# A change to a kernel

A Trainium2 kernel in raw Bass. Each change is traced through the code before it is run; then its result is given, and at the end why.

## The inputs

From the reference program:

~~~python
kernel_name = 'mk_adaln_d1_jaxref_r4_c97d4c'
~~~

The reference program's inputs, by name, type and shape:

~~~text
L0_attn_x: float32 [2, 2048, 256]
L0_attn_rms_mix_w: float32 [256]
L0_attn_rms_ffn_w: float32 [256]
L0_attn_Wg: float32 [256, 256]
L0_attn_bg: float32 [256]
L0_attn_Wv: float32 [256, 256]
L0_attn_bv: float32 [256]
L0_attn_Wd: float32 [256, 256]
L0_attn_bd: float32 [256]
L0_attn_W_gate: float32 [768, 256]
L0_attn_W_up: float32 [768, 256]
L0_attn_W_out: float32 [256, 768]
L0_ffn_router_w: float32 [256, 8]
L0_ffn_w1: float32 [8, 256, 704]
L0_ffn_v1: float32 [8, 256, 704]
L0_ffn_w2: float32 [8, 704, 256]
L0_ffn_bias: float32 [256]
L0_c: float32 [2, 256]
L0_wmod: float32 [256, 1536]
~~~

## The kernel

This version passes the check below. Parts that the changes do not touch are left out, as marked.

~~~python
from contextlib import ExitStack
import numpy as np
import concourse.bass as bass
from concourse import mybir
P = 128
B, S, D = 2, 2048, 256
T = B * S
KD = D // P
BLK = 512
TPB = BLK // P
NBLK = T // BLK
FA = 768
KFA = FA // P
# ... lines 14 to 19 stand in the diff
ROWS = E * REGION + P
MOE_TILES = (TOPK * T + E * (P - 1)) // P
SLOTS = 4
W13, W2 = KD * 2 * F, KF * D
EXPW = W13 + W2
EPS_LN, EPS_RMS = 1e-5, 1e-6
ALU = mybir.AluOpType
ACT = mybir.ActivationFunctionType
AX = mybir.AxisListType
F32, F32R = mybir.dt.float32, mybir.dt.float32r
BF16, I32, U32 = mybir.dt.bfloat16, mybir.dt.int32, mybir.dt.uint32
C_ID, C_TRI, C_IOTA, C_OFF, C_TOK, C_PAD = 0, P, 2 * P, 2 * P + TPB * E, 2 * P + TPB * E + E, 2 * P + TPB * E + E + B * TPB
C_TILE = C_PAD + 1
C_BUF = C_TILE + 1
C_N = C_BUF + E
V_BIAS, V_MIX, V_FFN, V_N = 0, 3 * KD, 4 * KD, 5 * KD
TAB_EXPERT, TAB_ROW, TAB_SPLIT, TAB_LOAD, TAB_BEFORE, TAB_BUF, TAB_N = 0, 1, 2, 3, 4, 5, 6
M_S1, M_A1, M_S2, M_A2, M_GBB, M_N = 0, 1, 2, 3, 4, 5
def constants():
    c = np.zeros((P, C_N), np.float32)
    p = np.arange(P)
    c[:, C_ID:C_ID + P] = np.eye(P)
# ... lines 42 to 49 left out
    c[:, C_BUF:C_BUF + E] = np.arange(E) % 2 * EXPW
# ... lines 51 to 59 left out
def ring_plan(banks):
    order = []
    for r in range(NBLK + 2):
        if r < NBLK:
# ... lines 64 to 66 left out
        if 1 <= r <= NBLK:
            order += [("gu", r - 1, k) for k in range(2 * KFA)]
    return {u: (n % banks, order[n - banks] if n >= banks else None) for n, u in enumerate(order)}
def adaln_moe_kernel(nc, x, gvd_t, gu_t, out_t, vecs, cond_t, wmod, bias, router, w13, w2, consts, out):
# ... lines 71 to 75 left out
    def at(name, shape, dt, offset=None):
        size = int(np.prod(shape[1:])) * (2 if dt == BF16 else 4)
        if offset is None:
            offset = place[0]
            place[0] = (offset + size + 31) // 32 * 32
        return nc.alloc_sbuf_tensor_at(name, shape, dt, offset=offset)
    with ctx:
        def sem(name):
            return ctx.enter_context(nc.semaphore(name))
        raw = at("raw", [P, 2 * EXPW], F32, base)
        keep = ((C_N + B * 2 * D + P + E + ROW + 2) * 4 + 6 * 32 + 31) // 32 * 32
        top_at = nc.sbuf_usable_end // 32 * 32 - keep
        place[0] = top_at
        cn = at("cn", [P, C_N], F32)
        gates = at("gates", [P, B, 2, D], F32)
        tab = at("tab", [P, P], I32)
        counts_i = at("counts_i", [P, E], I32)
        pad_rows = at("pad_rows", [P, ROW], F32)
        g_mark = at("g_mark", [P, 1], F32)
        place[0] = base + 2 * EXPW * 4
        w_moe_hi, w_moe_lo = (at(f"w_moe_{s}", [P, 2 * EXPW], F32R) for s in ("hi", "lo"))
        x_moe = at("x_moe", [P, SLOTS, ROW], F32)
# ... lines 98 to 104 stand in the diff
        assert place[0] <= top_at
        place[0] = base
        gvd_raw = at("gvd_raw", [P, KD, 3 * D], F32)
        assert place[0] <= base + EXPW * 4
        place[0] = base + EXPW * 4
        gvd_hi, gvd_lo = (at(f"gvd_{s}", [P, KD, 3 * D], F32R) for s in ("hi", "lo"))
        gu_hi, gu_lo = (at(f"gu_{s}", [P, KD, 2 * FA], F32R) for s in ("hi", "lo"))
        out_hi, out_lo = (at(f"out_{s}", [P, KFA, D], F32R) for s in ("hi", "lo"))
        hid_at = place[0]
        hid_hi, hid_lo = (at(f"hid_{s}", [P, KFA, BLK], F32R) for s in ("hi", "lo"))
        gu_raw = at("gu_raw", [P, KD, 2 * FA], F32, hid_at)
        wmod_sb = at("wmod_sb", [P, KD, 6 * D], F32, hid_at + KD * 2 * FA * 4)
        out_raw = at("out_raw", [P, KFA * D], F32, base + KD * 3 * D * 4)
        assert hid_at + 2 * KD * 2 * FA * 4 <= place[0]
        xnT_hi, xnT_lo = (at(f"xnT_{s}", [P, KD, BLK], F32R) for s in ("hi", "lo"))
        xn2T_hi, xn2T_lo = (at(f"xn2T_{s}", [P, KD, BLK], F32R) for s in ("hi", "lo"))
        mod = at("mod", [P, B, M_N, D], F32)
        x_sb = at("x_sb", [P, TPB, D], F32)
        x_again = at("x_again", [P, TPB, D], F32)
        h_sb = at("h_sb", [P, 2, TPB, D], F32)
        xa_sb = at("xa_sb", [P, 2, TPB, D], F32)
# ... lines 126 to 187 left out
        step_e = at("step_e", [P, E], F32)
        passed = at("passed", [P, E], F32)
        jump = at("jump", [P, E], F32)
        turn_mark = at("turn_mark", [P, 1], F32)
        tcol = at("tcol", [P, 2], F32)
        tcol2 = at("tcol2", [P, TAB_N], F32)
        meets, to_split, to_load, load_to = (at(n, [P, E], F32) for n in ("meets", "to_split", "to_load", "load_to"))
        assert place[0] <= top_at
        ident = cn[:, C_ID:C_ID + P]
        ps = ctx.enter_context(nc.psum_tensor("ps", [P, 8, BLK], F32))
        tp = [ps[:, RING, :], ps[:, RING + 1, :]]
        rt = ps[:, RING + 2, :]
        logits = rt[:, 0:TPB * E].rearrange("p (i e) -> p i e", e=E)
        ranks = rt[:, 64:64 + TPB * E].rearrange("p (i e) -> p i e", e=E)
        total = rt[:, 128:128 + E]
        routed = nc.dram_tensor("routed", [ROWS, ROW], F32, kind="Internal").ap()
        xf = x.rearrange("b s d -> (b s) d")
        consts_in, mod_in, raw_in = sem("consts_in"), sem("mod_in"), [sem(f"raw_in{n}") for n in range(3)]
        small_ready = sem("small_ready")
        cond_sig, cond_act, cond_rep = sem("cond_sig"), sem("cond_act"), sem("cond_rep")
        mod_mm, mod_rows = sem("mod_mm"), sem("mod_rows")
# ... lines 209 to 215 stand in the diff
        ssq_r, ms_r, rms_r, xn_r = sem("ssq_r"), sem("ms_r"), sem("rms_r"), sem("xn_r")
        xnT_t, xnT_h, xnT_l = sem("xnT_t"), sem("xnT_h"), sem("xnT_l")
        gvd_mm, gvd_act = sem("gvd_mm"), sem("gvd_act")
        xs_r, dec_r, scanned, carried = sem("xs_r"), sem("dec_r"), sem("scanned"), sem("carried")
        sT_t, xa_r = sem("sT_t"), sem("xa_r")
        ssq2_r, ms2_r, rms2_r, xn2_r = sem("ssq2_r"), sem("ms2_r"), sem("rms2_r"), sem("xn2_r")
        xn2T_t, xn2T_h, xn2T_l = sem("xn2T_t"), sem("xn2T_h"), sem("xn2T_l")
        gu_mm = sem("gu_mm")
        sig_r, gg_r, hf_r, hid_h, hid_l = (sem(n) for n in ("sig_r", "gg_r", "hf_r", "hid_h", "hid_l"))
        out_mm, xo_r = sem("out_mm"), sem("xo_r")
        x_again_in = sem("x_again_in")
        xg_r, x1_r = sem("xg_r"), sem("x1_r")
        bn2, aggr2, var_eps2, rstd2_r = sem("bn2"), sem("aggr2"), sem("var_eps2"), sem("rstd2_r")
        xh2, h2_scaled, h2_ready = sem("xh2"), sem("h2_scaled"), sem("h2_ready")
        base_r, base_out = sem("base_r"), sem("base_out")
        hT_t, hT_c = sem("hT_t"), sem("hT_c")
        logit_mm, z_r, exp_r, rank_mm = sem("logit_mm"), sem("z_r"), sem("exp_r"), sem("rank_mm")
        route, chosen_r, slots_r = sem("route"), sem("chosen_r"), sem("slots_r")
        scattered = [sem("scattered0"), sem("scattered1")]
        total_mm, tabs, tab_t, tab_ready = (sem(n) for n in ("total_mm", "tabs", "tab_t", "tab_ready"))
# ... lines 236 to 242 stand in the diff
            return ps[:, ring[kind, q.n, k][0], :]
        def wait_bank(eng, kind, q, k):
            last = ring[kind, q.n, k][1]
            if last is None:
                return
            lk, ln, i = last
            lq = q.near(ln - q.n)
            if lk == "gu":
                eng.wait_ge((gg_r, hf_r)[i % 2], lq.v * KFA + i // 2 + 1)
            else:
                eng.wait_ge(freed[lk][0], lq.v * freed[lk][1] + i + 1)
        def load_expert(eng, e, buf):
            def halves(ap):
                return ap if isinstance(e, int) else ap.rearrange("e a b -> (e a) b")
            o = buf * EXPW if isinstance(buf, int) else buf
            a = w13[e] if isinstance(e, int) else halves(w13)[bass.ds(e * D, D), :]
            b = w2[e] if isinstance(e, int) else halves(w2)[bass.ds(e * F, F), :]
            eng.dma_start(raw[:, bass.ds(o, W13)].rearrange("p (k n) -> p k n", k=KD),
# ... lines 261 to 273 stand in the diff
            act.activation(w_moe_hi[:, bass.ds(buf + W13, W2)], raw[:, bass.ds(buf + W13, W2)], ACT.Copy).then_inc(we_hi, 1)
        def split_w13_lo(v, e, buf, t=None):
            for n, (o, size) in enumerate(PIECES[:2]):
                v.wait_ge(we_hi, e * 3 + n + 1)
                w = bass.ds(buf + o, size)
                i = v.tensor_tensor(w_moe_lo[:, w], raw[:, w], f32(w_moe_hi[:, w]), ALU.subtract)
            i.then_inc(w13_lo, 1)
        def split_w2_lo(g, e, buf, t=None):
            g.wait_ge(we_hi, e * 3 + 3)
            if t is not None:
                g.wait_ge(we_hi, 3)
# ... lines 285 to 295 stand in the diff
            eng.tensor_tensor(hid_lo[:, m, :], hf_sb[:, m % 2, :], f32(hid_hi[:, m, :]), ALU.subtract).then_inc(hid_l, 1)
        def pad_experts(eng, experts):
            eng.wait_ge(counted, 1)
            for e in experts:
                n = eng.value_load(counts_i[0:1, e:e + 1], min_val=0, max_val=T)
                eng.dma_start(routed[bass.ds(n + e * REGION, P), :], pad_rows[:]).then_inc(pads_out, 16)
        def mark(g):
            g.tensor_tensor(g_mark[:], cn[:, 0:1], cn[:, 0:1], ALU.add)
        MOD_UNITS = [(0, 0), (1, 0), (0, 1), (0, 2), (1, 1), (1, 2)]
        def mod_ps(b, n):
            return ps[:, 3 * b + n // 2, (n % 2) * D:(n % 2 + 1) * D]
        def f32(ap):
            return ap.bitcast(F32)
        def body(step, stages):
            for r in range(-1, 3):
                step(r, None)
            with stages.Fori(0, 2, 1) as turn:
                step(3, turn)
                step(4, turn)
            for r in range(7, NBLK + 3):
                step(r, None)
        block = ctx.enter_context(nc.Block())
        @block.sync
        def _(sp):
            def load_x(q):
                if q.n >= 1:
                    sp.wait_ge(xh, q.v)
                sp.dma_start(x_sb[:], xf[bass.ds(q.half * BLK + q.par * S, BLK), :]
                             .rearrange("(i p) d -> p i d", p=P)).then_inc(x_in, 16)
            def load_x_again(q):
                if q.n >= 1:
                    sp.wait_ge(base_out, q.v * 16)
                sp.dma_start(x_again[:], xf[bass.ds(q.half * BLK + q.par * S, BLK), :]
                             .rearrange("(i p) d -> p i d", p=P)).then_inc(x_again_in, 16)
            sp.dma_start(ct[:], cond_t).then_inc(mod_in, 16)
            sp.dma_start(wmod_sb[:], wmod.rearrange("(k p) n -> p k n", p=P)).then_inc(mod_in, 16)
            sp.dma_start(cn[:], consts).then_inc(consts_in, 16)
            sp.dma_start(vec[:], vecs).then_inc(consts_in, 16)
            sp.dma_start(bias_row[:], bias.partition_broadcast(P)).then_inc(consts_in, 16)
            sp.dma_start(rw_sb[:], router).then_inc(consts_in, 16)
            load_x(Block512(0))
            sp.dma_start(gvd_raw[:], gvd_t.rearrange("(k p) n -> p k n", p=P)).then_inc(raw_in[0], 16)
            sp.dma_start(gu_raw[:], gu_t.rearrange("(k p) n -> p k n", p=P)).then_inc(raw_in[1], 16)
            sp.dma_start(out_raw[:].rearrange("p (k n) -> p k n", k=KFA),
                         out_t.rearrange("(k p) n -> p k n", p=P)).then_inc(raw_in[2], 16)
            def step(r, turn):
                q = Block512(r, turn)
                if 1 <= r + 1 < NBLK:
                    load_x(q.near(1))
                if r == 2:
                    sp.wait_ge(w_lo[0], 1)
                    sp.wait_ge(w_lo[2], 1)
                    load_expert(sp, 0, 0)
                if 2 <= r < NBLK + 2:
# ... lines 350 to 356 stand in the diff
            sp.wait_ge(base_out, NBLK * 16)
            sp.wait_ge(pads_out, E * 16)
        @block.tensor
        def _(pe):
            def three(dst, a_hi, a_lo, b_hi, b_lo, first, last):
                pe.matmul(dst, a_hi, b_hi, start=first, stop=False)
                pe.matmul(dst, a_lo, b_hi, start=False, stop=False)
                return pe.matmul(dst, a_hi, b_lo, start=False, stop=last)
            pe.wait_ge(mod_in, 32)
            pe.wait_ge(cond_rep, 1)
            for b, n in MOD_UNITS:
                for k in range(KD):
                    mm = pe.matmul(ps[:, 3 * b + n, :], ct_rep[:, k * B + b, :],
                                   wmod_sb[:, k, n * BLK:(n + 1) * BLK], start=(k == 0), stop=(k == KD - 1))
                mm.then_inc(mod_mm, 1)
            def xn_transposes(q):
                pe.wait_ge(xn_r, q.v + 1)
                for c in range(KD):
                    if q.n >= 4:
                        pe.wait_ge(hT_c, (q.v - 4) * KD + c + 1)
                    elif q.n >= 2:
# ... lines 378 to 380 left out
                    for i in range(TPB):
                        mm = pe.transpose(tp[c][:, i * P:(i + 1) * P], xn_sb[:, i, c * P:(c + 1) * P], ident)
                    mm.then_inc(xnT_t, 1)
            def gvd(q, units):
                for n in units:
# ... lines 386 to 390 left out
                    for k in range(KD):
                        mm = three(bank("gvd", q, n), gvd_hi[:, k, w], gvd_lo[:, k, w],
                                   xnT_hi[:, k, :], xnT_lo[:, k, :], k == 0, k == KD - 1)
                    mm.then_inc(gvd_mm, 1)
            def state_transposes(q):
                pe.wait_ge(carried, (q.v + 1) * KD)
                for u in range(2):
                    if q.n + 1 < NBLK:
# ... lines 399 to 401 left out
                    for i in range(2):
                        for c in range(KD):
                            t = (2 * u + i) * P
                            mm = pe.transpose(tp[u][:, i * D + c * P:i * D + (c + 1) * P],
                                              sg_sb[:, c, t:t + P], ident)
                    mm.then_inc(sT_t, 1)
            def xn2_transposes(q):
                pe.wait_ge(xn2_r, q.v + 1)
                for c in range(KD):
                    pe.wait_ge(xa_r, q.v * 2 + c + 1)
                    for i in range(TPB):
                        mm = pe.transpose(tp[c][:, i * P:(i + 1) * P], xn_sb[:, i, c * P:(c + 1) * P], ident)
                    mm.then_inc(xn2T_t, 1)
            def gate_up(q, m):
                if m == 0:
                    pe.wait_ge(xn2T_l, (q.v + 1) * KD)
                for j in range(2):
# ... lines 419 to 421 left out
                    for k in range(KD):
                        mm = three(bank("gu", q, n), gu_hi[:, k, w], gu_lo[:, k, w],
                                   xn2T_hi[:, k, :], xn2T_lo[:, k, :], k == 0, k == KD - 1)
                    mm.then_inc(gu_mm, 1)
            def ffn_out(q, u):
# ... lines 427 to 429 left out
                for i in range(2):
                    t = slice((2 * u + i) * P, (2 * u + i + 1) * P)
                    for k in range(KFA):
                        mm = three(bank("out", q, u)[:, i * D:(i + 1) * D], hid_hi[:, k, t], hid_lo[:, k, t],
                                   out_hi[:, k, :], out_lo[:, k, :], k == 0, k == KFA - 1)
                mm.then_inc(out_mm, 1)
            def h2_transposes(q):
                pe.wait_ge(h2_ready, q.v + 1)
                for c in range(KD):
                    if q.n + 2 < NBLK:
# ... lines 440 to 442 left out
                    for i in range(TPB):
                        mm = pe.transpose(tp[c][:, i * P:(i + 1) * P], rows[:, q.par, i, c * P:(c + 1) * P], ident)
                    mm.then_inc(hT_t, 1)
            def router_logits(q):
                pe.wait_ge(hT_c, (q.v + 1) * KD)
                pe.wait_ge(slots_r, q.v + 1)
                for i in range(TPB):
                    for k in range(KD):
                        mm = pe.matmul(logits[:, i, :], hT_sb[:, k, i * P:(i + 1) * P], rw_sb[:, k, :],
                                       start=(k == 0), stop=(k == KD - 1))
                mm.then_inc(logit_mm, 1)
            def rank_tokens(q):
                pe.wait_ge(chosen_r, q.v + 1)
                for i in range(TPB):
# ... lines 457 to 459 left out
                    mm = pe.matmul(ranks[:, i, :], ones[:], seen_b[:], start=False, stop=True)
                mm.then_inc(rank_mm, 1)
            def step(r, turn):
# ... lines 463 to 469 left out
                if 0 <= r < NBLK:
# ... lines 471 to 473 left out
                if 0 <= r < NBLK:
# ... lines 475 to 477 left out
                if 0 <= r < NBLK:
                    gvd(q, [4, 5])
                if 2 <= r < NBLK + 2:
# ... lines 481 to 483 left out
                if r + 1 < NBLK:
# ... lines 485 to 487 left out
                if 2 <= r < NBLK + 2:
# ... lines 489 to 491 left out
                for m in range(KFA):
                    if m == 1 and 0 <= r < NBLK:
                        state_transposes(q)
                    if m == 4 and 0 <= r < NBLK:
                        xn2_transposes(q)
                    if 1 <= r <= NBLK:
# ... lines 498 to 500 left out
            pe.wait_ge(slots_r, NBLK + 1)
# ... lines 502 to 505 left out
        def _(act):
# ... lines 507 to 549 left out
            def store_base(q):
                act.wait_ge(base_r, q.v + 1)
                act.dma_start(out[bass.ds(q.half * BLK + q.par * S, BLK), :]
# ... lines 553 to 574 left out
            def xn2(q):
                act.wait_ge(rms2_r, q.v + 1)
                act.wait_ge(xnT_t, (q.v + 2) * KD if q.n + 1 < NBLK else NBLK * KD)
# ... lines 578 to 591 left out
            def hidden_hi(q, m):
                act.wait_ge(hf_r, q.v * KFA + m + 1)
                if m == 0 and q.n >= 1:
                    act.wait_ge(out_mm, q.v * 2)
                act.activation(hid_hi[:, m, :], hf_sb[:, m % 2, :], ACT.Copy).then_inc(hid_h, 1)
            def h2_copy(q):
                for c in range(KD):
                    act.wait_ge(hT_t, q.v * KD + c + 1)
                    if c == 0:
                        act.wait_ge(slots_r, q.v + 1)
                    act.activation(hT_sb[:, c, :], tp[c], ACT.Copy).then_inc(hT_c, 1)
            def router_exp(q):
                act.wait_ge(z_r, q.v + 1)
                act.activation(ee[:], zz[:], ACT.Exp).then_inc(exp_r, 1)
            def step(r, turn):
                q = Block512(r, turn)
                nxt, routing, ffn = q.near(1), q.near(-3), q.near(-1)
                gvd_on, ffn_on = 0 <= r < NBLK, 1 <= r <= NBLK
                if r == -1:
                    split_gvd()
                if gvd_on:
# ... lines 613 to 619 stand in the diff
                    h2_copy(routing)
                if gvd_on:
                    gvd_activations(q, [2])
                if r >= 3:
                    store_base(routing)
                if r == NBLK + 2:
                    split_w13_hi(act, 1, EXPW)
                    split_w2_hi(act, 1, EXPW)
                if r >= 3:
                    router_exp(routing)
                if r + 1 < NBLK:
                    front(nxt)
                if gvd_on:
                    gvd_activations(q, [3, 4, 5])
                if r + 1 < NBLK:
                    xn(nxt)
                if r == -1:
                    copy_rows()
                if r + 1 < NBLK:
                    xn_hi(nxt)
                if r == -1:
# ... lines 641 to 657 left out
        def _(v):
# ... lines 659 to 680 left out
            v.tensor_tensor(ct_sig[:], ct[:], ct_sig[:], ALU.mult).then_inc(cond_act, 1)
# ... lines 682 to 694 left out
            def gate_rows():
# ... lines 696 to 698 left out
                v.scalar_tensor_tensor(gf, g_raw[:], -1.0, g_raw[:], ALU.mult, ALU.max).then_inc(mod_rows, 1)
                v.tensor_scalar(g_raw[:], g_raw[:], 0.0, 2.0, ALU.is_ge, ALU.mult).then_inc(mod_rows, 1)
# ... lines 701 to 703 left out
                v.scalar_tensor_tensor(gf, g_raw[:], -1.0, gf, ALU.add, ALU.mult).then_inc(mod_rows, 1)
                v.wait_ge(mod_rows, 7)
                for b in range(B):
                    i = v.tensor_tensor(mod[:, b, M_GBB, :], gates[:, b, 1, :], bias_row[:], ALU.mult)
                i.then_inc(mod_rows, 1)
            def split_gvd():
                v.wait_ge(w_hi[0], 1)
                for k in range(KD):
                    i = v.scalar_tensor_tensor(gvd_lo[:, k, :], gvd_raw[:, k, :], vec[:, V_MIX + k:V_MIX + k + 1],
                                               f32(gvd_hi[:, k, :]), ALU.mult, ALU.subtract)
# ... lines 714 to 722 left out
            def front_centre(q):
                v.wait_ge(x_in, (q.v + 1) * 16)
                layer_norm_stats(q, x_sb, stats, mv, bn, aggr)
                for i in range(TPB):
                    a = v.scalar_tensor_tensor(h_sb[:, q.par, i, :], x_sb[:, i, :], mv[:, i, 0:1],
                                               mod[:, q.par, M_A1, :], ALU.subtract, ALU.mult)
                a.then_inc(xh, 1)
            def front_scale(q):
                v.wait_ge(rstd_r, q.v + 1)
                v.wait_ge(xh, q.v + 1)
                for i in range(TPB):
                    a = v.scalar_tensor_tensor(h_sb[:, q.par, i, :], h_sb[:, q.par, i, :], rstd[:, i:i + 1],
                                               mod[:, q.par, M_S1, :], ALU.mult, ALU.add)
                a.then_inc(h_ready, 1)
            def xn_lo(q):
                for c in range(KD):
                    v.wait_ge(xnT_h, q.v * KD + c + 1)
                    v.tensor_tensor(xnT_lo[:, c, :], tp[c], f32(xnT_hi[:, c, :]), ALU.subtract).then_inc(xnT_l, 1)
            def scan(q, c):
                v.wait_ge(gvd_act, q.v * 3 * KD + 3 * c + 3)
                v.tensor_scalar(dec_sb[:, c, :], dec_sb[:, c, :], 0.998, 0.001, ALU.mult, ALU.add).then_inc(dec_r, 1)
# ... lines 744 to 747 left out
                v.tensor_tensor_scan(sg_sb[:, c, :], dec_sb[:, c, :], tv_sb[:, c, :], carry[:, q.par, c:c + 1],
                                     ALU.mult, ALU.add).then_inc(scanned, 1)
# ... lines 750 to 759 left out
            def xn2_lo(q):
                for c in range(KD):
                    v.wait_ge(xn2T_h, q.v * KD + c + 1)
                    v.tensor_tensor(xn2T_lo[:, c, :], tp[c], f32(xn2T_hi[:, c, :]), ALU.subtract).then_inc(xn2T_l, 1)
            def hidden(q, m):
                v.wait_ge(sig_r, q.v * KFA + m + 1)
                v.tensor_tensor(gg_sb[:, m % 2, :], bank("gu", q, 2 * m), sig_sb[:, m % 2, :], ALU.mult).then_inc(gg_r, 1)
# ... lines 767 to 770 left out
                v.tensor_tensor(hf_sb[:, m % 2, :], bank("gu", q, 2 * m + 1), gg_sb[:, m % 2, :], ALU.mult).then_inc(hf_r, 1)
# ... lines 772 to 778 left out
            def gate_xo(q):
                v.wait_ge(xo_r, (q.v + 1) * 2)
                v.tensor_tensor(xo_sb[:], xo_sb[:], gates[:, q.par, 0, :].unsqueeze(1).to_broadcast([P, TPB, D]),
                                ALU.mult).then_inc(xg_r, 1)
            def norm2_centre(q):
# ... lines 784 to 786 left out
                for i in range(TPB):
                    a = v.scalar_tensor_tensor(rows[:, q.par, i, 0:D], x_again[:, i, :], mv2[:, i, 0:1],
                                               mod[:, q.par, M_A2, :], ALU.subtract, ALU.mult)
                a.then_inc(xh2, 1)
            def norm2_scale(q):
                v.wait_ge(rstd2_r, q.v + 1)
                v.wait_ge(xh2, q.v + 1)
                for i in range(TPB):
                    a = v.scalar_tensor_tensor(rows[:, q.par, i, 0:D], rows[:, q.par, i, 0:D], rstd2[:, i:i + 1],
                                               mod[:, q.par, M_S2, :], ALU.mult, ALU.add)
                a.then_inc(h2_ready, 1)
            ROUTE = 11
            def softmax_start(q):
# ... lines 800 to 802 left out
                v.tensor_tensor(zz[:], logits, mx[:].unsqueeze(2).to_broadcast([P, TPB, E]), ALU.subtract).then_inc(z_r, 1)
            def top2(q):
# ... lines 805 to 808 left out
                link(v.tensor_tensor(pp[:], ee[:], mx[:].unsqueeze(2).to_broadcast([P, TPB, E]), ALU.mult))
# ... lines 810 to 823 left out
                v.tensor_tensor(rows[:, q.par, :, D:D + E], chosen[:], pp[:], ALU.mult).then_inc(chosen_r, 1)
            SLOT = 5
            def slots(q):
# ... lines 827 to 829 left out
                for k in range(2):
                    i = v.tensor_tensor(pos_k[:, k], pos[:], hot[:, k], ALU.mult)
# ... lines 832 to 838 left out
            def step(r, turn):
                q = Block512(r, turn)
                nxt, routing, adding, ffn = q.near(1), q.near(-3), q.near(-2), q.near(-1)
                gvd_on, add_on, ffn_on, route_on = 0 <= r < NBLK, 2 <= r < NBLK + 2, 1 <= r <= NBLK, r >= 3
# ... lines 843 to 847 left out
                if r + 1 < NBLK:
                    front_centre(nxt)
                if r == NBLK + 2:
                    split_w13_lo(v, 0, 0)
                if r + 1 < NBLK:
# ... lines 853 to 863 left out
                    add_ffn(adding, 0)
                if r == -1:
                    first_rows(1)
                    last_rows()
                    split_gvd()
                if r + 1 < NBLK:
                    xn_lo(nxt)
                if route_on:
                    slots(routing)
                if add_on:
                    add_ffn(adding, 1)
                    gate_xo(adding)
                if ffn_on:
                    hidden(ffn, 0)
                if gvd_on:
                    add_state(q)
                if r == 0:
                    gate_rows()
                if ffn_on:
                    hidden(ffn, 1)
                if add_on:
# ... lines 885 to 894 stand in the diff
                    hidden(ffn, 3)
                if ffn_on:
                    hidden(ffn, 4)
                    hidden(ffn, 5)
                if gvd_on:
                    xn2_lo(q)
                if ffn_on:
                    hidden_lo(v, ffn, 5)
            body(step, v)
            v.wait_ge(total_mm, 1)
            link = chain(tabs, 0)
            link(v.tensor_copy(counts[:], total))
            v.tensor_copy(counts_i[:], counts[:]).then_inc(counted, 1)
            link(v.tensor_scalar(tiles_f[:], counts[:], 1.0, float(P - 1), ALU.max, ALU.add))
            link(v.tensor_copy(tiles_i[:], tiles_f[:]))
            link(v.tensor_scalar(tiles_i[:], tiles_i[:], P.bit_length() - 1, None, ALU.logical_shift_right))
            link(v.tensor_copy(tiles_f[:], tiles_i[:]))
            v.tensor_tensor_scan(tiles_end[:], ones_f[:], tiles_f[:], 0.0, ALU.mult, ALU.add)
            link(v.tensor_scalar(step_e[:], tiles_f[:], -float(P), float(REGION), ALU.mult, ALU.add))
            v.tensor_scalar(meets[:], tiles_end[:], cn[:, C_TILE:C_TILE + 1], None, ALU.is_equal)
            link(v.tensor_scalar(passed[:], tiles_end[:], cn[:, C_TILE:C_TILE + 1], None, ALU.is_le))
            v.tensor_reduce(tcol2[:, TAB_EXPERT:TAB_EXPERT + 1], passed[:, 0:E - 1], AX.X, ALU.add)
            v.scalar_tensor_tensor(to_split[:], cn[:, C_IOTA:C_IOTA + E], 2.0, meets[:], ALU.add, ALU.mult)
            v.scalar_tensor_tensor(to_load[:], cn[:, C_IOTA:C_IOTA + E], 4.0, meets[:], ALU.add, ALU.mult)
            v.tensor_tensor(load_to[:], cn[:, C_BUF:C_BUF + E], meets[:], ALU.mult)
            link(v.tensor_tensor(jump[:], passed[:], step_e[:], ALU.mult))
# ... lines 921 to 925 left out
            link(v.scalar_tensor_tensor(tcol[:, 1:2], cn[:, C_TILE:C_TILE + 1], float(P), tcol[:, 1:2],
                                        ALU.mult, ALU.add))
# ... lines 928 to 930 left out
            split_w13_lo(v, 1, EXPW)
        @block.gpsimd
        def _(g):
# ... lines 934 to 952 left out
            def split_gu():
                g.wait_ge(w_hi[1], 1)
                g.tensor_tensor(gu_lo[:], gu_raw[:], f32(gu_hi[:]), ALU.subtract).then_inc(w_lo[1], 1)
            def split_out():
                g.wait_ge(w_hi[2], 1)
                g.tensor_tensor(out_lo[:].rearrange("p k n -> p (k n)"), out_raw[:],
                                f32(out_hi[:].rearrange("p k n -> p (k n)")), ALU.subtract).then_inc(w_lo[2], 1)
            def gated_value(q, c):
                g.wait_ge(gvd_act, q.v * 3 * KD + 3 * c + 2)
                g.tensor_tensor(tv_sb[:, c, :], sg_sb[:, c, :], tv_sb[:, c, :], ALU.mult).then_inc(xs_r, 1)
# ... lines 963 to 975 left out
            def scatter(q, tiles_of):
# ... lines 977 to 979 left out
                for i in tiles_of:
                    for k in range(2):
                        g.indirect_dma_start(routed, bass.IndirectOffsetOnAxis(ap=slot_i[:, q.par, k, i:i + 1], axis=0),
                                             rows[:, q.par, i, :], None)\
                            .then_inc(scattered[q.par], 16)
            def step(r, turn):
                q = Block512(r, turn)
                nxt, routing, adding, ffn = q.near(1), q.near(-3), q.near(-2), q.near(-1)
                gvd_on, add_on, ffn_on, route_on = 0 <= r < NBLK, 2 <= r < NBLK + 2, 1 <= r <= NBLK, r >= 3
                if r + 1 < NBLK:
# ... lines 990 to 992 left out
                if r + 1 < NBLK:
# ... lines 994 to 998 left out
                if r == NBLK + 2:
                    for e in range(2):
                        split_w2_lo(g, e, e * EXPW)
# ... lines 1002 to 1010 left out
                    norm2(adding)
                if ffn_on:
                    hidden_lo(g, ffn, 1)
                if ffn_on:
                    hidden_lo(g, ffn, 2)
                if route_on:
                    scatter(routing, [2])
                if ffn_on:
                    hidden_lo(g, ffn, 3)
                if r == 1:
                    split_out()
                if r == 2:
                    g.wait_ge(mod_rows, 8)
                if add_on:
                    result_base(adding)
                if ffn_on:
                    hidden_lo(g, ffn, 4)
                if route_on:
                    scatter(routing, [3])
            g.wait_ge(small_ready, 3)
            g.dma_start(routed[E * REGION:ROWS, :], pad_rows[:]).then_inc(scattered[0], 16)
            g.dma_start(out[T:T + P, :], pad_rows[:, 0:D]).then_inc(scattered[1], 16)
            body(step, g)
        rows_in = [sem(f"rows_in{n}") for n in range(SLOTS)]
        xT_t, xT_h, xT_l, a_mm, b_mm, gelu_r, hid_r = (sem(n) for n in ("xT_t", "xT_h", "xT_l", "a_mm", "b_mm", "gelu_r", "hid_r"))
        hidT_t, hidT_h, hidT_l, y_r = (sem(n) for n in ("hidT_t", "hidT_h", "hidT_l", "y_r"))
        gate_steps, gates_r, y_sum, added = sem("gate_steps"), sem("gates_r"), sem("y_sum"), sem("added")
        PS_Y, PS_HT, PS_XT = 4, 5, 7
        y_ps, xT_ps = ps[:, PS_Y, 0:D], ps[:, PS_XT, 0:KD * P]
        hidT_ps = ps[:, PS_HT:PS_HT + 2, :].rearrange("p a n -> p (a n)")[:, 0:KF * P]
        class Tile:
            def __init__(self, n, turn=None):
                self.n, self.turn, self.par, self.slot = n, turn, n % 2, n % SLOTS
                self.v = n if turn is None else turn * SLOTS + n
                self.round = n // SLOTS if turn is None else turn + n // SLOTS
            def near(self, d):
                return Tile(self.n + d, self.turn)
        ALONE = 3
        def tiles(engine, first, step, last):
            engine.wait_ge(tab_ready, 1)
            first(Tile(0))
            for n in range(1, ALONE):
                step(Tile(n))
            with engine.Fori(0, (MOE_TILES - ALONE) // SLOTS, 1) as turn:
                for n in range(ALONE, ALONE + SLOTS):
                    step(Tile(n, turn))
            last(Tile(MOE_TILES - 1))
        assert (MOE_TILES - ALONE) % SLOTS == 0
        def entry(eng, which, t, top):
            return eng.value_load(tab[which:which + 1, bass.ds(t.v, 1)], min_val=0, max_val=top)
        def split_behind(eng, e, t, split):
            with eng.If(e > 0):
                split(eng, e, (e & 1) * EXPW, t)
        def to_be_split(eng, t):
            return entry(eng, TAB_SPLIT, t, E - 1)
        @block.sync
        def _(sp):
            def load_rows(t):
                row = entry(sp, TAB_ROW, t, E * REGION)
                if t.n >= SLOTS:
                    sp.wait_ge(xT_t, t.v - SLOTS + 1)
                    sp.wait_ge(gates_r, t.v - SLOTS + 1)
                sp.dma_start(x_moe[:, t.slot, :], routed[bass.ds(row, P), :]).then_inc(rows_in[t.slot], 16)
            def load_behind(t):
                e = entry(sp, TAB_LOAD, t, E - 1)
                with sp.If(e > 0):
                    load_weights(sp, entry(sp, TAB_BEFORE, t, E - 2), e, entry(sp, TAB_BUF, t, EXPW))
            sp.wait_ge(tab_ready, 1)
            for b in range(2):
                sp.wait_ge(scattered[b], NBLK // 2 * 32 * TPB + 16)
# ... lines 1081 to 1091 left out
        def _(pe):
            def three(dst, a_hi, a_lo, b_hi, b_lo, first, last):
                pe.matmul(dst, a_hi, b_hi, start=first, stop=False)
                pe.matmul(dst, a_lo, b_hi, start=False, stop=False)
                return pe.matmul(dst, a_hi, b_lo, start=False, stop=last)
            def x_transposes(t):
                pe.wait_ge(rows_in[t.slot], t.round * 16 + 16)
                if t.n >= 1:
                    pe.wait_ge(xT_l, t.v)
                for k in range(KD):
                    mm = pe.transpose(xT_ps[:, k * P:(k + 1) * P], x_moe[:, t.slot, k * P:(k + 1) * P], ident)
                mm.then_inc(xT_t, 1)
            def first_products(t, e):
                pe.wait_ge(w13_lo, e + 1)
                pe.wait_ge(xT_l, t.v + 1)
                for n in range(4):
                    if t.n >= 1 and n == 0:
                        pe.wait_ge(gelu_r, t.v)
                    if t.n >= 1 and n == 2:
                        pe.wait_ge(hid_r, t.v)
                    for k in range(KD):
                        w = bass.ds((e & 1) * EXPW + (k * 2 * F + n * FH), FH)
                        mm = three(ps[:, n, 0:FH], xT_moe_hi[:, t.par, k, :], xT_moe_lo[:, t.par, k, :],
                                   w_moe_hi[:, w], w_moe_lo[:, w], k == 0, k == KD - 1)
                    if n % 2:
                        mm.then_inc((a_mm, b_mm)[n // 2], 1)
            def hid_transposes(t):
                pe.wait_ge(hid_r, t.v + 1)
                if t.n >= 1:
                    pe.wait_ge(hidT_l, t.v)
                for k in range(KF):
                    mm = pe.transpose(hidT_ps[:, k * P:(k + 1) * P], hid_moe[:, k * P:(k + 1) * P], ident)
                mm.then_inc(hidT_t, 1)
            def second_product(t, e):
                pe.wait_ge(w2_lo, e + 1)
# ... lines 1127 to 1137 stand in the diff
                x_transposes(t)
                first_products(t, e)
                x_transposes(t.near(1))
                pe.reg_mov(kept, e)
            def step(t):
                e = entry(pe, TAB_EXPERT, t, E - 1)
                hid_transposes(t.near(-1))
                first_products(t, e)
                x_transposes(t.near(1))
                second_product(t.near(-1), pe.snap(kept, min_val=0, max_val=E - 1))
                pe.reg_mov(kept, e)
            def last(t):
                hid_transposes(t)
                second_product(t, pe.snap(kept, min_val=0, max_val=E - 1))
            tiles(pe, first, step, last)
        @block.scalar
        def _(act):
            def xT_split(t):
                act.wait_ge(xT_t, t.v + 1)
                if t.n >= 2:
                    act.wait_ge(b_mm, t.v - 1)
                act.activation(xT_moe_hi[:, t.par].rearrange("p k n -> p (k n)"), xT_ps, ACT.Copy).then_inc(xT_h, 1)
            def gelu(t):
                act.wait_ge(a_mm, t.v + 1)
                if t.n >= 1:
                    act.wait_ge(hid_r, t.v)
                act.activation(gelu_moe[:], ps[:, 0:2, 0:FH], ACT.Gelu).then_inc(gelu_r, 1)
            def hidT_split(t):
                act.wait_ge(hidT_t, t.v + 1)
                if t.n >= 1:
                    act.wait_ge(y_mm, t.v)
                act.activation(hidT_hi[:].rearrange("p k n -> p (k n)"), hidT_ps, ACT.Copy).then_inc(hidT_h, 1)
# ... lines 1170 to 1185 left out
        @block.vector
        def _(v):
            def take_gates(t):
                e = entry(v, TAB_EXPERT, t, E - 1)
                g, tok = gate_moe[:, t.slot, :], x_moe[:, t.slot, D + E:D + E + 1]
                v.wait_ge(rows_in[t.slot], t.round * 16 + 16)
                v.tensor_scalar(g[:, 1:2], tok, float(S), None, ALU.is_ge)
                v.tensor_copy(g[:, 0:1], x_moe[:, t.slot, bass.ds(e + D, 1)]).then_inc(gate_steps, 1)
                v.wait_ge(gate_steps, t.v * 2 + 1)
                v.tensor_tensor(g[:, 2:3], g[:, 0:1], g[:, 1:2], ALU.mult).then_inc(gate_steps, 1)
                v.wait_ge(gate_steps, t.v * 2 + 2)
                v.tensor_tensor(g[:, 3:4], g[:, 0:1], g[:, 2:3], ALU.subtract)
                if t.n >= ALONE:
                    v.wait_ge(added, (t.v - ALONE + 1) * 16)
                v.tensor_copy(tok_moe[:, t.slot, :], tok).then_inc(gates_r, 1)
            def xT_rest(t):
                v.wait_ge(xT_h, t.v + 1)
                v.tensor_tensor(xT_moe_lo[:, t.par].rearrange("p k n -> p (k n)"), xT_ps,
                                f32(xT_moe_hi[:, t.par].rearrange("p k n -> p (k n)")), ALU.subtract).then_inc(xT_l, 1)
            def multiply(t):
                v.wait_ge(gelu_r, t.v + 1)
# ... lines 1207 to 1212 stand in the diff
                v.wait_ge(y_mm, t.v + 1)
                v.wait_ge(gates_r, t.v + 1)
                if t.n >= 2:
                    v.wait_ge(added, (t.v - 1) * 16)
                for b in range(B):
                    i = v.scalar_tensor_tensor(y_moe[:, t.slot, b, :], y_ps, gate_moe[:, t.slot, 3 - b:4 - b],
                                               gates[:, b, 1, :], ALU.mult, ALU.mult)
# ... lines 1220 to 1230 stand in the diff
                hidT_rest(t)
                take_gates(t.near(1))
            def step(t):
                e = to_be_split(v, t)
                multiply(t)
                xT_rest(t.near(1))
                gate_y(t.near(-1))
                hidT_rest(t)
                take_gates(t.near(1))
                split_behind(v, e, t, split_w13_lo)
            tiles(v, first, step, gate_y)
        @block.gpsimd
        def _(g):
            def add_rows(t):
                g.wait_ge(y_r, t.v + 1)
                g.tensor_tensor(y_moe[:, t.slot, 0, :], y_moe[:, t.slot, 0, :], y_moe[:, t.slot, 1, :], ALU.add)\
                    .then_inc(y_sum, 1)
                g.wait_ge(y_sum, t.v + 1)
                if t.n >= 1:
                    g.wait_ge(added, t.v * 16)
                mark(g)
                g.indirect_dma_start(out, bass.IndirectOffsetOnAxis(ap=tok_moe[:, t.slot, :], axis=0),
# ... lines 1253 to 1287 left out
~~~

## The check

Each version is built for the chip and then run in the instruction-level simulator with its race detector on. The run must end, and the outputs must be finite and agree with the reference within bounds. A version can fail by a data race, a semaphore race, a deadlock, NaN or inf, wrong values, a read of memory that it has not written, or a refusal by the build. The simulator fills memory that was never written with NaN and refuses most reads of bytes that still belong to an earlier tile.

## Change 1, to the kernel above

~~~diff
--- before.py
+++ after.py
@@ -14,6 +14,7 @@
 E, F, TOPK = 8, 704, 2
 KF = -(-F // P)
 F_LAST = F - (KF - 1) * P
+assert 2 * F_LAST == P
 FH = F // 2
 ROW = D + E + 1
 REGION = T + P
@@ -98,7 +99,7 @@
         xT_moe_hi, xT_moe_lo = (at(f"xT_moe_{s}", [P, 2, KD, P], F32R) for s in ("hi", "lo"))
         gelu_moe = at("gelu_moe", [P, 2, FH], F32)
         hid_moe = at("hid_moe", [P, KF * P], F32)
-        hidT_hi, hidT_lo = (at(f"hidT_{s}", [P, KF, P], F32R) for s in ("hi", "lo"))
+        hidT_hi, hidT_lo = at("hidT_hi", [P, KF, P], F32R), at("hidT_lo", [P, KF - 1, P], F32R)
         y_moe = at("y_moe", [P, SLOTS, 2, D], F32)
         gate_moe = at("gate_moe", [P, SLOTS, 4], F32)
         tok_moe = at("tok_moe", [P, SLOTS, 1], I32)
@@ -209,7 +210,7 @@
         w_hi, w_lo = ([sem(f"{n}_{part}") for n in ("gvd_w", "gu_w", "out_w")] for part in ("hi", "lo"))
         gu_scaled = sem("gu_scaled")
         rows_copied = sem("rows_copied")
-        raw_loaded = sem("raw_loaded")
+        raw_loaded, LOAD = sem("raw_loaded"), 16 * (2 + P // F_LAST)
         x_in = sem("x_in")
         bn, aggr, var_eps, rstd_r = sem("bn"), sem("aggr"), sem("var_eps"), sem("rstd_r")
         xh, h_scaled, h_ready = sem("xh"), sem("h_scaled"), sem("h_ready")
@@ -236,7 +237,6 @@
         TABS = 11
         slot_steps = sem("slot_steps")
         counted, pads_out = sem("counted"), sem("pads_out")
-        padding = sem("padding")
         we_hi, w13_lo, w2_lo, y_mm = sem("we_hi"), sem("w13_lo"), sem("w2_lo"), sem("y_mm")
         freed = {"gvd": (gvd_act, 3 * KD), "out": (xo_r, 2)}
         def bank(kind, q, k):
@@ -261,13 +261,14 @@
                           a.rearrange("(k p) n -> p k n", p=P)).then_inc(raw_loaded, 16)
             eng.dma_start(raw[:, bass.ds(o + W13, W2 - D)].rearrange("p (k n) -> p k n", k=KF - 1),
                           b[0:(KF - 1) * P, :].rearrange("(k p) n -> p k n", p=P)).then_inc(raw_loaded, 16)
-            eng.dma_start(raw[0:F_LAST, bass.ds(o + EXPW - D, D)], b[(KF - 1) * P:F, :]).then_inc(raw_loaded, 16)
+            for p in range(0, P, F_LAST):
+                eng.dma_start(raw[p:p + F_LAST, bass.ds(o + EXPW - D, D)], b[(KF - 1) * P:F, :]).then_inc(raw_loaded, 16)
         PIECES = [(0, 2 * F), (2 * F, 2 * F), (W13, W2)]
         def split_w13_hi(act, e, buf, t=None):
-            act.wait_ge(raw_loaded, e * 48 + 48)
+            act.wait_ge(raw_loaded, e * LOAD + LOAD)
             if t is not None:
                 act.wait_ge(y_mm, t.v)
-                act.wait_ge(raw_loaded, 48)
+                act.wait_ge(raw_loaded, LOAD)
             for o, n in PIECES[:2]:
                 act.activation(w_moe_hi[:, bass.ds(buf + o, n)], raw[:, bass.ds(buf + o, n)], ACT.Copy).then_inc(we_hi, 1)
         def split_w2_hi(act, e, buf, t=None):
@@ -285,11 +286,11 @@
             w = bass.ds(buf + W13, W2)
             g.tensor_tensor(w_moe_lo[:, w], raw[:, w], f32(w_moe_hi[:, w]), ALU.subtract).then_inc(w2_lo, 1)
         def load_weights(sp, before, e, buf):
-            sp.wait_ge(raw_loaded, e * 48)
+            sp.wait_ge(raw_loaded, e * LOAD)
             sp.wait_ge(w13_lo, before)
             sp.wait_ge(w2_lo, before)
             if not isinstance(e, int):
-                sp.wait_ge(raw_loaded, 48)
+                sp.wait_ge(raw_loaded, LOAD)
             load_expert(sp, e, buf)
         def hidden_lo(eng, q, m):
             eng.wait_ge(hid_h, q.v * KFA + m + 1)
@@ -350,7 +351,7 @@
                     load_x_again(q.near(-2))
             body(step, sp)
             sp.wait_ge(out_mm, NBLK * 2)
-            sp.wait_ge(raw_loaded, 48)
+            sp.wait_ge(raw_loaded, LOAD)
             load_expert(sp, 1, 1)
             load_weights(sp, 1, 2, 0)
             pad_experts(sp, range(0, E, 2))
@@ -613,7 +614,6 @@
                     gvd_activations(q, [0, 1])
                 if r == NBLK + 2:
                     act.wait_ge(out_mm, NBLK * 2)
-                    act.wait_ge(padding, 1)
                     split_w13_hi(act, 0, 0)
                     split_w2_hi(act, 0, 0)
                 if r >= 3:
@@ -885,10 +885,6 @@
                     norm2_centre(adding)
                 if ffn_on:
                     hidden(ffn, 2)
-                if r == NBLK + 1:
-                    for e in range(2):
-                        i = v.memset(raw[F_LAST:P, (e + 1) * EXPW - D:(e + 1) * EXPW], 0.0)
-                    i.then_inc(padding, 1)
                 if add_on:
                     norm2_scale(adding)
                 if ffn_on:
@@ -1127,11 +1123,12 @@
                 pe.wait_ge(hidT_l, t.v + 1)
                 if t.n >= 1:
                     pe.wait_ge(y_r, t.v)
-                for k in range(KF):
+                for k in range(KF - 1):
                     w = bass.ds((e & 1) * EXPW + (W13 + k * D), D)
-                    mm = three(y_ps, hidT_hi[:, k, :], hidT_lo[:, k, :], w_moe_hi[:, w], w_moe_lo[:, w],
-                               k == 0, k == KF - 1)
-                mm.then_inc(y_mm, 1)
+                    three(y_ps, hidT_hi[:, k, :], hidT_lo[:, k, :], w_moe_hi[:, w], w_moe_lo[:, w], k == 0, False)
+                w = bass.ds((e & 1) * EXPW + (EXPW - D), D)
+                pe.matmul(y_ps, hidT_hi[:, KF - 1, :], w_moe_hi[:, w], start=False, stop=False)
+                pe.matmul(y_ps, hidT_hi[0:F_LAST, KF - 1, :], w_moe_lo[0:F_LAST, w], start=False, stop=True).then_inc(y_mm, 1)
             kept = pe.alloc_register("expert_of_tile_before")
             def first(t):
                 e = entry(pe, TAB_EXPERT, t, E - 1)
@@ -1207,6 +1204,7 @@
                 v.wait_ge(b_mm, t.v + 1)
                 if t.n >= 1:
                     v.wait_ge(hidT_t, t.v)
+                v.tensor_tensor(hid_moe[:, F:KF * P], ps[:, 3, FH - F_LAST:FH], gelu_moe[:, 1, FH - F_LAST:FH], ALU.mult)
                 v.tensor_tensor(hid_moe[:, 0:F].rearrange("p (h n) -> p h n", h=2), ps[:, 2:4, 0:FH], gelu_moe[:],
                                 ALU.mult).then_inc(hid_r, 1)
             def gate_y(t):
@@ -1220,11 +1218,13 @@
                 i.then_inc(y_r, 1)
             def hidT_rest(t):
                 v.wait_ge(hidT_h, t.v + 1)
-                v.tensor_tensor(hidT_lo[:].rearrange("p k n -> p (k n)"), hidT_ps,
-                                f32(hidT_hi[:].rearrange("p k n -> p (k n)")), ALU.subtract).then_inc(hidT_l, 1)
+                full = (KF - 1) * P
+                v.tensor_tensor(hidT_lo[:].rearrange("p k n -> p (k n)"), hidT_ps[:, 0:full],
+                                f32(hidT_hi[:, 0:KF - 1, :].rearrange("p k n -> p (k n)")), ALU.subtract)
+                v.tensor_tensor(hidT_hi[F_LAST:P, KF - 1, :], hidT_ps[F_LAST:P, full:],
+                                f32(hidT_hi[F_LAST:P, KF - 1, :]), ALU.subtract).then_inc(hidT_l, 1)
             def first(t):
                 take_gates(t)
-                v.memset(hid_moe[:, F:KF * P], 0.0)
                 xT_rest(t)
                 multiply(t)
                 xT_rest(t.near(1))
~~~

### Trace

1. Diff, in order.
- Constants: `assert 2 * F_LAST == P`.
- SBUF: `hidT_lo` shrinks from `[P, KF, P]` to `[P, KF - 1, P]`; `y_moe`, `gate_moe`, `tok_moe` slide down.
- Semaphore: `LOAD` replaces 48 on `raw_loaded`; `padding` is removed.
- `load_expert`: the last 64 rows of w2 go to partitions 0:64 and 64:128.
- Waits in `split_w13_hi`, `load_weights` and the sync block use `LOAD`.
- The act wait on `padding` and the vector memset of `raw[F_LAST:P, ...]` go.
- `second_product`: five triples, then a K=128 and a K=64 matmul, bank 4.
- `multiply`: new write of `hid_moe[:, F:KF*P]`; the memset in `first` goes.
- `hidT_rest`: two instructions, the second in place on `hidT_hi[64:128, 5, :]`.

2. Numbers. F=704, KF=6, F_LAST=704-640=64, so the assert holds. FH=352, W13=2816, W2=1536, EXPW=4352. `range(0, 128, 64)` gives p=0, 64. Each expert issues 1+1+2=4 DMAs, 64 increments; LOAD=16*(2+128//64)=64. Agreement.

3. `raw_loaded` sequence. Expert 0 loads at r==2 and brings 64. The sync block waits `raw_loaded, LOAD` and then loads expert 1, reaching 128. `load_weights(sp, 1, 2, 0)` waits 2*64=128 before expert 2. For e=7 the wait is 448 and the final value 512. Can a partial fill from two experts meet a wait? `split_w13_hi` waits (e+1)*64, and expert e+1 is not issued until (e+1)*64 has been reached, so only the full set of four meets it. The dynamic waits on `LOAD` are below e*LOAD for e>=1. Closed.

4. Does the second copy land on live bytes? For buffer 0 it covers bytes 16384..17408 from base. `gvd_raw` is 0..6144, `out_raw` 6144..12288, and `gvd_hi` starts at 17408. Nothing lives there at r==2. For buffer 1 it covers 33792..34816, inside `gu_hi` (29696..41984). `sp.wait_ge(out_mm, NBLK * 2)` precedes it; PE's last `gate_up` comes before the last `ffn_out`, and matmuls complete in program order. Later reloads wait `w13_lo` and `w2_lo` at `before`, whose increments follow the vector and gpsimd reads of raw, which themselves follow act's reads through `we_hi`. Closed by those waits.

5. Did `padding` order anything else? It ordered the vector memset against act's reads of raw; those bytes now come by DMA under `raw_loaded`. Act's writes of `w_moe_hi` cover 34816..69632: `gu_hi` tail, `gu_lo`, `out_hi`, `out_lo`, and `hid_hi` up to 69632. All are read by PE before `out_mm` reaches NBLK*2, and `hidden_lo` reads of `hid_hi` come before PE through `hid_l`. The kept `act.wait_ge(out_mm, NBLK * 2)` covers them. No wait on `padding` is printed any more, so no wait is stranded.

6. Moved buffers. `hidT_lo` loses 512 bytes. The layout, assuming the printed sizes are packed in 32-byte steps: x_moe ends at 121408, the xT pair at 125504, gelu at 128320, hid_moe at 131392, hidT_hi at 134464, hidT_lo at 137024 (was 137536). y_moe is then 137024..145216 and gate/tok follow. `xa_sb` is 134144..142336, so y_moe's new low bytes fall in a buffer it already covered. Gate and tok fall on phase-one scratch whose lines are left out. Could that scratch still be in use? Their first write is in `take_gates`, after `v.wait_ge(rows_in[...])`. The rows DMA comes after sync's waits on `base_out` (NBLK*16), `pads_out`, `tab_ready` and both `scattered` totals, so the feed-forward, store and scatter consumers are finished. Closed.

7. `hid_moe[:, 704:768]`. Who writes it before PE's sixth transpose? `multiply` writes it for every tile, tile 0 included, just ahead of the instruction that increments `hid_r`. VectorE is strict FIFO, so the increment of the later one follows. Source: hidden column 640..703 is h=1, n=288..351, and `FH - F_LAST:FH` is 288:352; bank 2+1=3 matches `ps[:, 3, ...]`. Shapes are all [128, 64], with one PSUM input. `b_mm` t+1 and `gelu_r` t+1 are waited; PE rewrites banks 2 and 3 only after `hid_r`, and act rewrites `gelu_moe` only after `hid_r`. Overwriting old hid columns waits `hidT_t, t.v`. Closed.

8. `hidT_rest`. `full`=640. First instruction: output [128, 640], `hidT_ps[:, 0:640]`, `hidT_hi[:, 0:5, :]` flattened, 640. Second: partitions 64:128, 128 columns, bank 6; output and the SBUF input both start at partition 64, the other input is PSUM. Output and input are the same elements in order, and a PSUM operand excludes the two-port mode, so the split-port overlap warning does not apply. The SBUF input was written by act before `hidT_h`. The two instructions share no bytes that one writes and the other reads: chunk 5 is untouched by the first.

9. Does the in-place write race act's next `hidT_split`? Tile t+1 on act waits `y_mm, t+1`; PE increments that after waiting `hidT_l, t+1`, which the second vector instruction posts. The vector write for t+1 waits `hidT_h`, which act posts after that same `y_mm`. The ring closes both ways. PE's rewrite of `hidT_ps` waits `hidT_l`, after both vector reads.

10. Values. Chunk 5: transposed rows 0:64 and 64:128 both hold hidden 640..703. Act writes hi in both; the vector turns rows 64:128 into x-hi, the lo part. `w_moe_hi` last block has the same w2 rows in both halves. The K=128 matmul gives hi·w_hi + lo·w_hi. The last gives hi·w_lo from `[0:F_LAST]` of both operands. Together that is the old triple. `hidT_lo[:, k, :]` is read only for k=0..4, inside its shape. `EXPW - D` = 4096 = W13+5*256. Good.

11. Flags and row groups. k=0 starts the group; `three(..., k == 0, False)` never stops; the K=64 matmul carries `stop=True` and the only `y_mm` increment. Could a 64-row tile beside full-array matmuls collide in bank 4? The PSUM rule in the Trainium skill concerns different row tiles running at once; rows 0:64 are shared with the full-array matmul before it, and no tile on rows 64:128 is issued. Both operands start at partition 0 with K=64, and M=128 matches y_ps. F32R operands on both sides come from F32R outputs of activation or tensor_tensor. Legal as far as stated.

12. Never-written bytes: `w_moe_hi`/`w_moe_lo` partitions 64:128 of the last block are computed from raw, now fully loaded for both buffers. No deadlock: no wait was added except those with adjusted counts, all reachable. Lines 1081 to 1091 and 1170 to 1185 are left out; whether they name `raw_loaded` cannot be read.

13. Weighing. No fault found. The riskiest new access is the in-place write of `hidT_hi[F_LAST:P, KF - 1, :]`, closed by `act.wait_ge(y_mm, t.v)` together with PE's `hidT_l` wait. Remaining doubt sits with the builder's view of the K=64 F32R matmul and one extra dynamic DMA per load. The forecast is a pass.

Verdict before the run: it passes the check (chance of passing: 88 in 100).

### Result

The version passed the check.

## Why change 1 passed

A near version failed with a data race:

~~~text
RaceCondition: Single-core race (core 0)
READ(hid_moe_62) without proper synchronization with prior op WRITE(hid_moe_62) which is DVE instruction #792, but this READ is only synchronized with DVE instructions through #791.
Prior Instruction I-7170 : DVE TensorTensor wait:S[b_mm]>=1 out=[dt.float32@hid_moe_62_set:[[768, 128], [1, 704]]] in=[dt.float32@ps_set+1024:[[4096, 128], [512, 2], [1, 352]], dt.float32@gelu_moe_61_set:[[704, 128], [1, 704]]] op=AluOpType.mult  update:S[hid_r]++1
Current Instruction I-7171 : DVE TensorCopy out=[dt.float32@hid_moe_62_set+704:[[768, 128], [1, 64]]] in=[dt.float32@hid_moe_62_set+640:[[768, 128], [1, 64]]]  update:S[hid_twice]++1
~~~

From that version to this one:

~~~diff
--- before.py
+++ after.py
@@ -1029,5 +1029,5 @@
             body(step, g)
         rows_in = [sem(f"rows_in{n}") for n in range(SLOTS)]
-        xT_t, xT_h, xT_l, a_mm, b_mm, gelu_r, hid_r, hid_twice = (sem(n) for n in ("xT_t", "xT_h", "xT_l", "a_mm", "b_mm", "gelu_r", "hid_r", "hid_twice"))
+        xT_t, xT_h, xT_l, a_mm, b_mm, gelu_r, hid_r = (sem(n) for n in ("xT_t", "xT_h", "xT_l", "a_mm", "b_mm", "gelu_r", "hid_r"))
         hidT_t, hidT_h, hidT_l, y_r = (sem(n) for n in ("hidT_t", "hidT_h", "hidT_l", "y_r"))
         gate_steps, gates_r, y_sum, added = sem("gate_steps"), sem("gates_r"), sem("y_sum"), sem("added")
@@ -1117,6 +1117,4 @@
                     pe.wait_ge(hidT_l, t.v)
                 for k in range(KF):
-                    if k == KF - 1:
-                        pe.wait_ge(hid_twice, t.v + 1)
                     mm = pe.transpose(hidT_ps[:, k * P:(k + 1) * P], hid_moe[:, k * P:(k + 1) * P], ident)
                 mm.then_inc(hidT_t, 1)
@@ -1207,7 +1205,7 @@
                 if t.n >= 1:
                     v.wait_ge(hidT_t, t.v)
+                v.tensor_tensor(hid_moe[:, F:KF * P], ps[:, 3, FH - F_LAST:FH], gelu_moe[:, 1, FH - F_LAST:FH], ALU.mult)
                 v.tensor_tensor(hid_moe[:, 0:F].rearrange("p (h n) -> p h n", h=2), ps[:, 2:4, 0:FH], gelu_moe[:],
                                 ALU.mult).then_inc(hid_r, 1)
-                v.tensor_copy(hid_moe[:, F:KF * P], hid_moe[:, F - F_LAST:F]).then_inc(hid_twice, 1)
             def gate_y(t):
                 v.wait_ge(y_mm, t.v + 1)
~~~

The easiest place to break is `hid_moe[:, F:KF * P]`, which must repeat hidden columns 640 to 703. The passing version computes them directly: `v.tensor_tensor(hid_moe[:, F:KF * P], ps[:, 3, FH - F_LAST:FH], gelu_moe[:, 1, FH - F_LAST:FH], ALU.mult)`. Its inputs are bank 3 and `gelu_moe`, covered by the `b_mm` and `gelu_r` waits. It reads nothing that VectorE has just written, and its output does not overlap the following product.

The near version instead issued `v.tensor_copy(hid_moe[:, F:KF * P], hid_moe[:, F - F_LAST:F])` straight after the product. The message names the pair: I-7170 writes 704 columns (DVE #792), and I-7171 reads 64 columns from +640 while synchronized only through #791. I-7170 increments `hid_r`, but no VectorE wait on it stood before the copy. The PE wait on `hid_twice` ordered only the transpose.

The deciding rule is that a same-engine read-after-write on VectorE needs a wait or an explicit drain in between. It comes from the message and from the Trainium skill's VectorE page, which measured a stale tail when `tensor_copy` reads the tile just written.

In the passing version the `hid_r` increment sits on the second product, and PE waits for it. The in-place write of `hidT_hi[F_LAST:P, KF - 1, :]` is held by `hidT_h`, `hidT_l` and `y_mm`.

The trace in hindsight. The forecast was right. Step 7 decided it for the near version's fault; steps 8 and 9 close the in-place write.

Step 6 is false: "x_moe ends at 121408". From base, 4*265*4=4240 bytes put its padded end at 108704. `y_moe` is then 124320..132512, not "137024..145216", and lies over `x_again` and `h_sb`, not `xa_sb`. Gate and tok are at 132512..132592 in `h_sb`, not in left-out scratch. Its waits still close the reuse.

Step 3 is false at "below e*LOAD for e>=1": at e=1 the two would be equal, harmlessly, since `load_weights` is never called with e=1 here.

Step 7 infers completion from VectorE's FIFO. The pass settles the build's and checker's acceptance of the K=64 F32R matmul and the extra DMA, not the chip's.

To carry over. When a change makes VectorE duplicate columns of a tile it has just produced, check whether the duplicate reads that tile, which needs a semaphore wait or an explicit drain in between, or is recomputed from inputs already waited for.
